# A change to a kernel

A Trainium2 kernel in raw Bass. Each change is traced through the code before it is run; then its result is given, and at the end why.

## The inputs

The reference program's inputs, by name, type and shape:

~~~text
x: float32 [1, 256, 256]
ctx_768: float32 [1, 4096, 192]
L0_xattn_prompt: float32 [1, 64, 256]
L0_xattn_w_prompt: float32 [256, 192]
L0_xattn_w_img: float32 [256, 192]
L0_xattn_w_q: float32 [256, 512]
L0_xattn_w_k: float32 [192, 512]
L0_xattn_w_v: float32 [192, 512]
L0_xattn_w_out: float32 [512, 256]
L0_xattn_b_out: float32 [256]
L0_attn_Wq_down: float32 [256, 1024]
L0_attn_Wk_down: float32 [256, 1024]
L0_attn_Wv_down: float32 [256, 1024]
L0_attn_Wq_up_c: float32 [64, 8]
L0_attn_Wq_up_e: float32 [64, 8]
L0_attn_Wk_up_c: float32 [64, 8]
L0_attn_Wk_up_e: float32 [64, 8]
L0_attn_Wv_up: float32 [64, 16]
L0_attn_Wc: float32 [256, 256]
L0_ffn_gate_w: float32 [256, 8]
L0_ffn_base_wgu: float32 [256, 1408]
L0_ffn_base_wd: float32 [704, 256]
L0_ffn_exp_wgu: float32 [8, 256, 1408]
L0_ffn_exp_wd: float32 [8, 704, 256]
~~~

## The kernel

This version passes the check below. Parts that the changes do not touch are left out, as marked.

~~~python
import math
from contextlib import ExitStack
import numpy as np
import concourse.bass as bass
from concourse import mybir
F32 = mybir.dt.float32
F32R = mybir.dt.float32r
ALU = mybir.AluOpType
ACT = mybir.ActivationFunctionType
AX_X = mybir.AxisListType.X
P = 128
T, C = 256, 256
TT, CC = T // P, C // P
D_CTX = 192
REST = D_CTX - P
N_CTX, N_PROMPT = 4096, 64
KEYS = N_CTX + N_PROMPT + T
JT = (KEYS + P - 1) // P
CHUNK = 512
NCH = (KEYS + CHUNK - 1) // CHUNK
XH, XD = 8, 64
PAIRS = XH // 2
AH, AL, AD = 16, 64, 16
AG = AH // 4
WPAD = C + 16
E, I = 8, 704
IFULL, ITAIL = I // P, I % P
ICH = IFULL + 1
EPS = 1e-5
NEG = -1e30
def keys_of(c):
    return min(CHUNK, KEYS - c * CHUNK)
def tiles_of(c):
    return range(4 * c, min(4 * c + 4, JT))
def rows_of(jt):
    return min(P, KEYS - jt * P)
def place(p, c):
    return p * NCH + (c if p == 0 else (c + 1) % NCH)
RAW = ((0, 1), (1, 2), (2, 4), (4, 6), (6, 8))
KEYS_AT = {0: NCH - 1} | {4 * c + 3: c for c in range(NCH - 1)}
LOOKS_AT = {}
# ... lines 42 to 45 left out
LAG = 3
VG = [(_jt, min(_jt + 2, JT)) for _jt in range(0, JT, 2)]
def values_at(n):
    g, odd = divmod(n - JT - LAG - 2, 2)
    return g if not odd and 0 <= g < len(VG) else None
def rope_tables():
    half = AD // 2
# ... lines 53 to 57 left out
    for r in range(4):
# ... lines 59 to 61 left out
        tab[swapped, :T] = sin.T * np.tile(np.float32([-1, 1]), half // 2)[:, None]
# ... lines 63 to 66 left out
def perceiver(nc, x, ctxT, promptT, w_prompt, w_img, w_q, w_k, w_v, w_out, b_out, wdT, ups, w_c,
              gate_w, base_wgu, base_wd, exp_wgu, exp_wd, rope, out):
    with ExitStack() as stack:
        sem_of = {}
        def sem(name):
            sem_of[name] = stack.enter_context(nc.semaphore(name))
            return sem_of[name]
        top = [0]
        def at(name, shape, dt, offset=None):
            size = int(np.prod(shape[1:])) * 4
            if offset is None:
                offset = base + top[0]
                top[0] += (size + 31) // 32 * 32
            return nc.alloc_sbuf_tensor_at(name, shape, dt, offset=offset)
        def psum(name):
            return stack.enter_context(nc.psum_tensor(name, [P, 512], F32))
        base = (nc.sbuf_base + 31) // 32 * 32
        ks_at = base + top[0]
        ks = at("ks", [P, 2, N_CTX], F32R)
        v_at = base + top[0]
        v = at("v", [P, JT, 4 * XD], F32)
        c_at = base + top[0]
        c1h = at("c1h", [P, KEYS], F32R)
        c1l = at("c1l", [P, KEYS], F32R)
        cr = at("cr", [P, KEYS], F32R)
        ks8 = at("ks8", [P, 2, 2, KEYS - N_CTX], F32R)
        qs_at = base + top[0]
        qh = at("qh", [P, XH, T], F32R)
        ql = at("ql", [P, XH, T], F32R)
        wk1h, wk1l, wkrh, wkrl = (at(n, [P, 512], F32R) for n in ("wk1h", "wk1l", "wkrh", "wkrl"))
        wv_at = base + top[0]
        wv1h, wv1l, wvrh, wvrl = (at(n, [P, 512], F32R) for n in ("wv1h", "wv1l", "wvrh", "wvrl"))
        weff = {n: at("weff_" + n, [P, CC, AH * 32], F32) for n in ("q", "k")}
        weff["v"] = at("weff_v", [P, CC, C], F32)
        ident_at = base + top[0]
        ident = at("ident", [P, P], F32)
        mask = at("mask", [P, 2 * P], F32)
        ones = at("ones", [P, P], F32)
        onesr = at("onesr", [P, P], F32R)
        gsel = at("gsel", [P, XD], F32)
        RING = 8
        ering_at = base + top[0]
        ering = at("ering", [P, RING, 512], F32)
        mb_at = base + top[0]
        mb = at("mb", [P, 2, 512], F32)
        xn = at("xn", [P, TT, C], F32, mb_at)
        xnT = at("xnT", [P, CC, T], F32, mb_at + TT * C * 4)
        diag = at("diag", [P, 512], F32R)
        den = at("den", [P, 512], F32)
        pvs = at("pvs", [P, T], F32)
        rden = at("rden", [P, T], F32)
        ot_at = base + top[0]
        ot = at("ot", [P, PAIRS, T], F32)
        xs = at("xs", [P, TT, C], F32)
        bb = at("bb", [P, C], F32)
        mx = at("mx", [P, 4, NCH], F32)
        m4 = at("m4", [P, 2, 4], F32)
        st = at("st", [P, TT, 6], F32)
        ag = at("ag", [P, TT, 2], F32)
        sd = at("sd", [P, TT], F32)
        rs = at("rs", [P, TT], F32)
        epst = at("epst", [P, 1], F32)
        spare = at("spare", [P, 1], F32)
        iota8 = at("iota8", [P, E], F32)
        gatew = at("gatew", [P, CC, E], F32)
        bdq = at("bdq", [P, 2, 32], F32)
        bdk = at("bdk", [P, 2, 32], F32)
        bdv = at("bdv", [P, 2, AD], F32)
        assert base + top[0] <= nc.sbuf_usable_end, (base + top[0], nc.sbuf_usable_end)
        wdt_s = at("wdt_s", [P, 3, 8, C], F32, ering_at)
        assert ering_at + 3 * 8 * C * 4 <= ot_at
        stage = [ks_at]
        def staged(name, shape):
            stage[0] += int(np.prod(shape[1:])) * 4
            assert stage[0] <= v_at
            return at(name, shape, F32, stage[0] - int(np.prod(shape[1:])) * 4)
        wq = staged("wq", [P, CC, XH * XD])
        xn0 = staged("xn0", [P, TT, C])
        wraw = staged("wraw", [P, 4, 512])
        wimg = at("wimg", [P, CC, D_CTX], F32, v_at + 8 * 2 * CHUNK * 4)
        wprm = at("wprm", [P, CC, D_CTX], F32, v_at + 8 * 2 * CHUNK * 4 + CC * D_CTX * 4)
        assert 8 * 2 * CHUNK * 4 + 2 * CC * D_CTX * 4 <= JT * 4 * XD * 4
        xnT0 = at("xnT0", [P, CC, T], F32, ot_at)
        prm = at("prm", [P, CC, N_PROMPT], F32, ot_at + CC * T * 4)
        assert CC * (T + N_PROMPT) <= PAIRS * T
        wout = at("wout", [P, PAIRS, C], F32, wv_at)
        raw = at("raw", [P, 8, 2, CHUNK], F32, v_at)
        SLOT = (CC * 2 * I + ICH * C) * 4
        s2_at = ks_at + 4 * SLOT
        assert c_at <= s2_at and s2_at + (3 * 2048 + AH * 3 * P) * 4 <= qs_at
        s2 = at("s2", [P, 3, 2048], F32, s2_at)
        pt = at("pt", [P, AH, 3 * P], F32, s2_at + 3 * 2048 * 4)
# ... lines 159 to 163 left out
        identr = at("identr", [P, P], F32R, qs_at + 30208)
        q2m = at("q2m", [P, 4, AG, T], F32, ering_at)
        v2 = at("v2", [P, TT, WPAD], F32, qs_at + 16384)
        wc = at("wc", [P, AG, C], F32, qs_at + 18560)
# ... lines 168 to 175 left out
        NSLOT = 4
# ... lines 177 to 180 left out
        def expert_buffer(name, shape, dt=F32R):
            ffn[0] += int(np.prod(shape[1:])) * 4
            assert ffn[0] <= ident_at
            return at(name, shape, dt, ffn[0] - int(np.prod(shape[1:])) * 4)
# ... lines 185 to 212 left out
        bank = [psum(f"bank{i}") for i in range(8)]
        ST, PJ, PR, PV, DEN = bank[0:3], bank[3], bank[4:6], bank[6], bank[7]
        XT = PR
        x_in, wdt_in, up_in, qw_in, cw_in, kw_in, vw_in, misc_in = (sem(n) for n in (
            "x_in", "wdt_in", "up_in", "qw_in", "cw_in", "kw_in", "vw_in", "misc_in"))
# ... lines 218 to 222 left out
        const_ready, bd_zero, bd_ready = sem("const_ready"), sem("bd_zero"), sem("bd_ready")
        fold_done, fold_out = sem("fold_done"), sem("fold_out")
        ln_ready, sd_ready, xn_ready, xt_done, xt_ready = (
            sem("ln_ready"), sem("sd_ready"), sem("xn_ready"), sem("xt_done"), sem("xt_ready"))
        dchain = sem("dchain")
# ... lines 228 to 230 left out
        chi, c1lo, c1lo8, crlo = sem("chi"), sem("c1lo"), sem("c1lo8"), sem("crlo")
# ... lines 232 to 239 left out
        den_out, pv_out, db_done, ot_ready = sem("den_out"), sem("pv_out"), sem("db_done"), sem("ot_ready")
        xo_done, xb_ready = sem("xo_done"), sem("xb_ready")
        kb_done, k2_ready = sem("kb_done"), sem("k2_ready")
        qk_done, qk_ready, v2_done, v2_ready = sem("qk_done"), sem("qk_ready"), sem("v2_done"), sem("v2_ready")
        s2_done, nb2_ready, p2_ready = sem("s2_done"), sem("nb2_ready"), sem("p2_ready")
        q2_ready, q2m_zero, q2m_ready, mask_ready = sem("q2_ready"), sem("q2m_zero"), sem("q2m_ready"), sem("mask_ready")
        rdx_ready, rt_done, rt_ready = sem("rdx_ready"), sem("rt_done"), sem("rt_ready")
        tp_done, tpa, tpd = sem("tp_done"), sem("tpa"), sem("tpd")
        y2_done, y2_ready, o2_done = sem("y2_done"), sem("y2_ready"), sem("o2_done")
        lg_done, ex_ready, ng_ready, cw_ready = sem("lg_done"), sem("ex_ready"), sem("ng_ready"), sem("cw_ready")
        gu_done, sg_ready, hid_ready, yd_done, acc_ready = (
            sem("gu_done"), sem("sg_ready"), sem("hid_ready"), sem("yd_done"), sem("acc_ready"))
        xh_ready, xl_ready, xt1_ready = sem("xh_ready"), sem("xl_ready"), sem("xt1_ready")
        guh, gul, wdh, wdl = sem("guh"), sem("gul"), sem("wdh"), sem("wdl")
        block = stack.enter_context(nc.Block())
        st_at, st_free = {}, []
        def takes(what, release, count):
            st_at[what] = len(st_free)
            st_free.append((release, count))
        for g in range(len(VG)):
            takes(("values", 0, g), vp_out, g + 1)
        for i in range(3):
            takes(("fold", i), fold_out, i + 1)
        for n in range(PAIRS * JT):
            takes(("scores", n), mid_ready, n + 1)
            if values_at(n) is not None:
                takes(("values", 1, values_at(n)), vp_out, len(VG) + values_at(n) + 1)
            if n % JT == LAG + 1 and n > JT:
                takes(("den", n // JT - 1), dsp_ready, n // JT)
        takes(("den", PAIRS - 1), ot_ready, PAIRS)
        def st_bank(*what):
            return ST[st_at[what] % 3]
        def key_cols(p, h, rows, lo, hi):
            if lo >= N_CTX:
                return ks8[rows, p % 2, h, lo - N_CTX:hi - N_CTX]
            return ks[rows, h, lo:hi]
        QP = (PV, DEN)
        def of_head(q, i, h):
            return q[:, 4 * i:4 * i + 4, :].rearrange("p (a two) t -> p a two t", two=2)[:, :, h, :]
        def quads(n):
            return n // JT * ((JT + 3) // 4) + n % JT // 4 + 1
        ALL = slice(0, P)
        LOOK_ORDER = [(c, k) for j in sorted(LOOKS_AT) for c, k in LOOKS_AT[j]]
        def looked(p, c, k):
            return 4 * NCH * p + (4 * c + k if p == 0 else LOOK_ORDER.index((c, k)))
        def expert(e):
            return (base_wgu, base_wd) if e == 0 else (exp_wgu[e - 1], exp_wd[e - 1])
        def GU(n):
            return bank[n % 6]
        def Y(e, tt):
            return bank[6 + (e + (tt if e == E else 0)) % 2][:, tt * C:(tt + 1) * C]
        def gate_up_pieces(e, main, tail):
            raw = wgu[e % NSLOT]
            return ((raw[:, :, 0:2 * P], main[e % 2][:, :, 0:2 * P]),
                    (raw[:, :, 2 * P:IFULL * P], main[e % 2][:, :, 2 * P:IFULL * P]),
                    (raw[:, :, IFULL * P:I], tail[e % 2][:, :, :]))
        def pt_dst(i):
            return pt[:, :, :].rearrange("p h k -> p (h k)")[:, 512 * i:512 * i + 512]
        @block.sync
        def _(sp):
            sp.dma_start(xs[:, :, :], x.rearrange("(t p) c -> p t c", p=P)).then_inc(x_in, 16)
            sp.dma_start(wq[:, :, :], w_q.rearrange("(a p) n -> p a n", p=P)).then_inc(qw_in, 16)
            def context_in(i):
                a, b = RAW[i]
                for part in range(2):
                    rows = P if part == 0 else REST
                    sp.dma_start(raw[0:rows, a:b, part, :],
                                 ctxT[part * P:part * P + rows, a * CHUNK:b * CHUNK].rearrange(
                                     "p (c k) -> p c k", k=CHUNK)).then_inc(raw_in[i], 16)
            def key_value_weights(i, w, arrived):
                sp.dma_start(wraw[:, 2 * i, :], w[0:P, :]).then_inc(arrived, 16)
                for half in range(2):
                    sp.dma_start(wraw[64 * half:64 * half + REST, 2 * i + 1, :], w[P:D_CTX, :]).then_inc(arrived, 16)
# ... lines 313 to 322 left out
            for h in range(2):
# ... lines 324 to 326 left out
                for n, bd in ((0, bdq), (1, bdk)):
                    sp.dma_start(bd[rows, h, 0:8], ups[2 * n]).then_inc(up_in, 16)
                    sp.dma_start(bd[rows, h, 8:16], ups[2 * n + 1]).then_inc(up_in, 16)
                sp.dma_start(bdv[rows, h, :], ups[4]).then_inc(up_in, 16)
            for n in range(3):
                sp.dma_start(wdt_s[:, n, :, :], wdT[n].rearrange("(k p) c -> p k c", p=P)).then_inc(wdt_in, 16)
            sp.dma_start(bb[:, :], b_out.rearrange("(a c) -> a c", a=1).broadcast_to([P, C])).then_inc(misc_in, 16)
            sp.dma_start(gatew[:, :, :], gate_w.rearrange("(a p) e -> p a e", p=P)).then_inc(misc_in, 16)
            sp.wait_ge(vp_out, 2 * len(VG))
            sp.dma_start(wout[:, :, :], w_out.rearrange("(a p) c -> p a c", p=P)).then_inc(wout_in, 16)
            for e in range(E + 1):
                s = e % NSLOT
# ... lines 339 to 355 left out
        def _(pool):
            pool.memset(ident[:], 0.0).then_inc(const_ready, 1)
            pool.memset(mask[:], 0.0).then_inc(const_ready, 1)
            pool.memset(ones[:], 1.0).then_inc(const_ready, 1)
# ... lines 360 to 388 left out
        CONST = 6 + E
        @block.scalar
        def _(act):
            def ln_root(n):
                for tt in range(TT):
                    act.wait_ge(ln_ready, TT * n + tt + 1)
                    act.activation(sd[:, tt:tt + 1], ag[:, tt, 1:2], ACT.Sqrt, bias=epst[:, 0:1]).then_inc(sd_ready, 1)
            def load_table(function):
                act.activation(spare[:, :], epst[:, :], function)
            def xt_copy(n, ct, xnT):
                act.wait_ge(xt_done, CC * n + ct + 1)
                act.activation(xnT[:, ct, :], XT[ct][:, 0:T], ACT.Copy).then_inc(xt_ready, 1)
            act.wait_ge(const_ready, CONST)
            ln_root(0)
            xt_copy(0, 0, xnT0)
            xt_copy(0, 1, xnT0)
            def weights_hi(i):
                act.wait_ge((kw_in, vw_in)[i], 48)
                for k, w in enumerate(((wk1h, wkrh), (wv1h, wvrh))[i]):
                    act.activation(w[:, :], wraw[:, 2 * i + k, :], ACT.Copy).then_inc(whi, 1)
            def queries_hi(i):
                act.wait_ge(qp_done, i + 1)
                for h in range(2):
                    for half in range(2):
                        rows, to = slice(64 * h, 64 * h + 64), slice(64 * half, 64 * half + 64)
                        act.activation(of_head(qh, i, h)[to], QP[i][rows, :].rearrange("p (a t) -> p a t", a=2),
                                       ACT.Copy).then_inc(qh_ready, 1)
            def context_hi(c):
                cols = slice(c * CHUNK, c * CHUNK + keys_of(c))
                if c < NCH - 1:
                    act.wait_ge(raw_in[[a <= c < b for a, b in RAW].index(True)], 32)
                    first, rest = raw[:, c, 0, :], raw[0:REST, c, 1, :]
                else:
                    act.wait_ge(xc_done, 1)
                    first, rest = PV[:, 0:keys_of(c)], DEN[0:REST, 0:keys_of(c)]
                act.activation(c1h[:, cols], first, ACT.Copy).then_inc(chi, 1)
                act.activation(cr[0:REST, cols], rest, ACT.Copy).then_inc(chi, 1)
            weights_hi(0)
            queries_hi(0)
            context_hi(0)
            weights_hi(1)
            def values_out(half, g):
                a, b = VG[g]
                act.wait_ge(vp_done, half * len(VG) + g + 1)
                if half == 0:
                    c = min(a // 4, NCH - 2)
                    act.wait_ge(crlo, c + 1)
                    act.wait_ge(c1lo, c + 1)
                ps = st_bank("values", half, g)
                r = rows_of(b - 1)
                act.activation(v[0:r, a:b, :], ps[0:r, 0:256 * (b - a)].rearrange("p (j d) -> p j d", d=4 * XD),
                               ACT.Copy).then_inc(vp_out, 1)
            def keys_hi(p, c, h):
                w = keys_of(c)
                rows = slice(64 * h, 64 * h + 64)
                act.wait_ge(kp_done, place(p, c) + 1)
                act.activation(key_cols(p, h, rows, c * CHUNK, c * CHUNK + w), PJ[rows, 0:w], ACT.Copy).then_inc(khi, 1)
            def mb_copy(p):
                act.wait_ge(mb_done, p + 1)
                if p >= 2:
                    act.wait_ge(mid_ready, JT * (p - 1))
                act.activation(mb[:, p % 2, :], PR[0][:, :], ACT.Copy).then_inc(mb_ready, 1)
            for c in range(NCH):
                if c + 1 < NCH:
                    context_hi(c + 1)
                if c == 1:
                    queries_hi(1)
                keys_hi(0, c, 0)
                keys_hi(0, c, 1)
                for g in range(2 * c, min(2 * c + 2, len(VG))):
                    values_out(0, g)
            for i, (nm, ct) in enumerate((("q", 0), ("q", 1), ("k", 0), ("k", 1))):
                ps = st_bank("fold", i) if i < 3 else PV
                act.wait_ge(fold_done, i + 1)
                act.activation(weff[nm][:, ct, :], ps[:, :], ACT.Copy).then_inc(fold_out, 1)
            act.wait_ge(fold_done, 5)
            act.activation(weff["v"][:, :, 0:C], DEN[:, :].rearrange("p (a m) -> p a m", a=CC), ACT.Copy).then_inc(fold_out, 1)
            mb_copy(0)
            def exp_tile(n):
                r = rows_of(n % JT)
                act.wait_ge(mid_ready, n + 1)
                e = ering[0:r, n % RING, :]
                act.activation(e, e, ACT.Exp, scale=XD ** -0.5).then_inc(e_ready, 1)
            def sums_out(p):
                act.wait_ge(pv_done, JT * (p + 1))
                if p:
                    act.wait_ge(ot_ready, p)
                act.activation(pvs[:, :], PV[:, 0:T], ACT.Copy).then_inc(pv_out, 1)
            for n in range(PAIRS * JT):
                p, j = divmod(n, JT)
                ahead = p + 1 < PAIRS
                if j == 0 and p:
# ... lines 481 to 493 left out
                if j == LAG + 1 and p:
                    act.wait_ge(db_done, p)
                    act.activation(rden[:, :], st_bank("den", p - 1)[:, 0:T], ACT.Copy).then_inc(dsp_ready, 1)
            sums_out(PAIRS - 1)
            def gate_up_hi(e, k):
                if k == 0:
                    act.wait_ge(ffn_in[e % NSLOT], 64 * (e // NSLOT + 1))
                    if e >= 2:
                        act.wait_ge(gu_done, ICH * (e - 1))
                raw, part = gate_up_pieces(e, gu_h, gt_h)[k]
                act.activation(part, raw, ACT.Copy).then_inc(guh, 1)
            load_table(ACT.Sqrt)
            act.wait_ge(pv_done, PAIRS * JT)
            for m, src in ((mask4[:, :, :], mask[:, P:2 * P].rearrange("p (a k) -> p a k", a=1).broadcast_to([P, 4, P])),
                           (mask2[:, :, :], mask[:, :].rearrange("p (a k) -> p a k", a=1).broadcast_to([P, 2, 2 * P])),
                           (identr[:, :], ident[:, :])):
                act.activation(m, src, ACT.Copy).then_inc(mask_ready, 1)
            ln_root(1)
            xt_copy(1, 0, xnT)
            load_table(ACT.Exp)
            for i in range(2):
                act.wait_ge(kb_done, i + 1)
                act.activation(k2[:, 2 * i:2 * i + 2, :], bank[5 + i][:, :].rearrange("p (g t) -> p g t", g=2),
                               ACT.Copy).then_inc(k2_ready, 1)
            act.wait_ge(qk_ready, 4)
            act.wait_ge(q2m_zero, 4)
            for r in (1, 3):
                act.activation(q2m[32 * r:32 * r + 32, r, :, :], q2[32 * r:32 * r + 32, :, :], ACT.Copy).then_inc(q2m_ready, 1)
            act.wait_ge(v2_done, 1)
            act.activation(v2[:, :, 0:C], bank[4][:, :].rearrange("p (t c) -> p t c", t=TT), ACT.Copy).then_inc(v2_ready, 1)
            for b in range(12):
                heads, w = heads_of(b)
# ... lines 526 to 532 left out
            for i in TP_BY_ACT:
                act.wait_ge(tp_done, i + 1)
                act.activation(pt_dst(i), bank[TP_BANK[i]][:, :], ACT.Copy).then_inc(tpa, 1)
            gate_up_hi(0, 0)
            gate_up_hi(0, 1)
            for half in range(2):
                act.wait_ge(rt_done, half + 1)
                act.activation(rt2[:, 2 * half:2 * half + 2, :], bank[2 + half][:, :].rearrange("p (g t) -> p g t", g=2),
                               ACT.Copy).then_inc(rt_ready, 1)
            load_table(ACT.Sqrt)
            gate_up_hi(0, 2)
            ln_root(2)
            for ct in range(CC):
                act.wait_ge(xt_done, 2 * CC + ct + 1)
                act.activation(xh[:, ct, :], XT[ct][:, 0:T], ACT.Copy).then_inc(xh_ready, 1)
            load_table(ACT.Silu)
            for ct in range(CC):
                act.wait_ge(xl_ready, ct + 1)
                xt_copy(2, ct, xnT)
            for e in range(E + 1):
                for i in range(ICH):
# ... lines 554 to 561 left out
                    if i == (3 if e < E else 0):
                        if e >= 2:
                            act.wait_ge(yd_done, TT * (e - 1))
                        act.activation(wd_h[e % 2][:, :, :], wd[e % NSLOT][:, :, :], ACT.Copy).then_inc(wdh, 1)
                    if e == 1 and i == 4:
                        act.wait_ge(ng_ready, 1)
# ... lines 568 to 570 left out
        def _(dve):
            chain = [0]
            def link(ins):
                chain[0] += 1
                ins.then_inc(dchain, 1)
                dve.wait_ge(dchain, chain[0])
            def layernorm(n, src, xn, added=None, added_done=None):
                for tt in range(TT):
                    if added:
                        dve.wait_ge(added_done, tt + 1)
                        link(dve.tensor_tensor(src[:, tt, :], added[tt][:, 0:C], src[:, tt, :], ALU.add))
                    link(dve.bn_stats(st[:, tt, :], src[:, tt, :]))
                    dve.bn_aggr(ag[:, tt, :], st[:, tt, :]).then_inc(ln_ready, 1)
                for tt in range(TT):
                    dve.wait_ge(sd_ready, TT * n + tt + 1)
                    link(dve.reciprocal(rs[:, tt:tt + 1], sd[:, tt:tt + 1]))
                    dve.tensor_scalar(xn[:, tt, :], src[:, tt, :], ag[:, tt, 0:1], rs[:, tt:tt + 1],
                                      ALU.subtract, ALU.mult).then_inc(xn_ready, 1)
            for bd in (bdq, bdk, bdv):
                dve.memset(bd[:], 0.0).then_inc(bd_zero, 1)
            link(dve.memset(gsel[:, :], 0.0))
            for r in range(4):
# ... lines 593 to 595 left out
            def weights_lo(i):
                for k, (w, h) in enumerate((((wk1l, wk1h), (wkrl, wkrh)), ((wv1l, wv1h), (wvrl, wvrh)))[i]):
                    dve.wait_ge(whi, 2 * i + k + 1)
                    dve.tensor_tensor(w[:, :], wraw[:, 2 * i + k, :], h[:, :].bitcast(F32), ALU.subtract).then_inc(wlo, 1)
            def queries_lo(i, k):
                h, half = divmod(k, 2)
                rows, to = slice(64 * h, 64 * h + 64), slice(64 * half, 64 * half + 64)
                dve.wait_ge(qh_ready, 4 * i + 4)
                dve.tensor_tensor(of_head(ql, i, h)[to], QP[i][rows, :].rearrange("p (a t) -> p a t", a=2),
                                  of_head(qh, i, h)[rows].bitcast(F32), ALU.subtract).then_inc(ql_ready, 1)
            def context_lo(c):
                w = keys_of(c)
                cols = slice(c * CHUNK, c * CHUNK + w)
                dve.wait_ge(chi, 2 * c + 2)
                rest = raw[0:REST, c, 1, :] if c < NCH - 1 else DEN[0:REST, 0:w]
                dve.tensor_tensor(cr[REST:P, cols], rest, cr[0:REST, cols].bitcast(F32), ALU.subtract).then_inc(crlo, 1)
                if c == NCH - 1:
                    dve.tensor_tensor(c1l[:, cols], PV[:, 0:w], c1h[:, cols].bitcast(F32), ALU.subtract).then_inc(c1lo8, 1)
            weights_lo(0)
            context_lo(0)
            weights_lo(1)
            def keys_lo(p, c, h):
                w = keys_of(c)
                rows, other = slice(64 * h, 64 * h + 64), slice(64 - 64 * h, 128 - 64 * h)
                lo, hi = c * CHUNK, c * CHUNK + w
                dve.wait_ge(khi, 2 * place(p, c) + h + 1)
                dve.tensor_tensor(key_cols(p, h, other, lo, hi), PJ[rows, 0:w],
                                  key_cols(p, h, rows, lo, hi).bitcast(F32), ALU.subtract).then_inc(klo, 1)
            def look_max(p, c, k):
                dve.wait_ge(pr_done, looked(p, c, k) + 1)
                dve.tensor_reduce(mx[:, k, c:c + 1], PR[k % 2][:, 0:keys_of(c)], AX_X, ALU.max).then_inc(pr_max, 1)
            def pair_max(p):
                dve.wait_ge(pr_max, 4 * NCH * (p + 1))
                link(dve.tensor_reduce(m4[:, p % 2, :], mx[:, :, :], AX_X, ALU.max))
                if p:
                    dve.wait_ge(mb_done, p)
                else:
                    dve.wait_ge(fold_done, 5)
                for k in range(4):
                    dve.tensor_scalar(diag[:, k * P:(k + 1) * P], ident[:, :], m4[:, p % 2, k:k + 1], None,
                                      ALU.mult).then_inc(dg_ready, 1)
            def up_projections():
                dve.wait_ge(const_ready, CONST)
                dve.wait_ge(up_in, 16 * 10)
                for bd in (bdq, bdk):
                    for k in range(2):
                        dst = bd[:, :, 16:24].rearrange("p h (m two) -> p h m two", two=2)
                        src = bd[:, :, 8:16].rearrange("p h (m two) -> p h m two", two=2)
                        dve.tensor_copy(dst[:, :, :, k], src[:, :, :, 1 - k]).then_inc(bd_ready, 1)
                dve.tensor_copy(onesr[:, :], ones[:, :]).then_inc(gsel_ready, 1)
            for c in range(NCH):
                if c + 1 < NCH:
                    context_lo(c + 1)
                if c < 2:
                    for k in range(2 * c, 2 * c + 2):
                        queries_lo(0, k)
                elif c < 6:
                    queries_lo(1, c - 2)
                keys_lo(0, c, 0)
                keys_lo(0, c, 1)
                if c >= 1:
                    for k in range(4):
                        look_max(0, c - 1, k)
            up_projections()
            for k in range(4):
                look_max(0, NCH - 1, k)
            pair_max(0)
            dve.wait_ge(misc_in, 32)
            dve.wait_ge(xn_ready, TT)
            for tt in range(TT):
                link(dve.tensor_tensor(xs[:, tt, :], xs[:, tt, :], bb[:, :], ALU.add))
            def sub_tile(n):
                p, jt = divmod(n, JT)
                r = rows_of(jt)
                dve.wait_ge(st_done, n + 1)
                if jt == 0:
                    dve.wait_ge(mb_ready, p + 1)
                if n >= RING:
                    dve.wait_ge(quad_done, quads(n - RING))
                dve.tensor_tensor(ering[0:r, n % RING, :], st_bank("scores", n)[0:r, :], mb[0:r, p % 2, :],
                                  ALU.subtract).then_inc(mid_ready, 1)
            def den_copy(p):
                dve.wait_ge(quad_done, quads(JT * (p + 1) - 1))
                if p:
                    dve.wait_ge(db_done, p)
                dve.tensor_copy(den[:, :], DEN[:, :]).then_inc(den_out, 1)
            def invert(p, part):
                if part == 0:
                    dve.wait_ge(dsp_ready, p + 1)
                q = slice(part * T // 4, (part + 1) * T // 4)
                ins = dve.reciprocal(rden[:, q], rden[:, q])
                if part < 3:
                    ins.then_inc(rden_ready, 1)
                else:
                    link(ins)
                    dve.wait_ge(rden_ready, 3 * (p + 1))
                    dve.wait_ge(pv_out, p + 1)
                    dve.tensor_tensor(ot[:, p, :], pvs[:, :], rden[:, :], ALU.mult).then_inc(ot_ready, 1)
            def normalise_last():
                p = PAIRS - 1
                dve.wait_ge(db_done, p + 1)
                for tt in range(TT):
                    q = slice(tt * P, (tt + 1) * P)
                    link(dve.reciprocal(rden[:, q], st_bank("den", p)[:, q]))
                    if tt == 0:
                        dve.wait_ge(pv_out, p + 1)
                    dve.tensor_tensor(ot[:, p, q], pvs[:, q], rden[:, q], ALU.mult).then_inc(ot_ready, 1)
            for n in range(PAIRS * JT):
                p, j = divmod(n, JT)
                sub_tile(n)
                if p + 1 < PAIRS:
                    if j in (1, 2):
                        keys_lo(p + 1, NCH - 1, j - 1)
                    if j and j % 4 == 0:
                        keys_lo(p + 1, j // 4 - 1, 0)
                    if j == 32 or (j > 4 and j % 4 == 1 and j < 32):
                        keys_lo(p + 1, (j - 1) // 4 - 1 if j < 32 else NCH - 2, 1)
                    for c, k in LOOKS_AT.get(j, ()):
                        look_max(p + 1, c, k)
                if j == LAG - 1 and p:
                    den_copy(p - 1)
                if p and LAG + 2 <= j < LAG + 6:
                    invert(p - 1, j - LAG - 2)
                if j == JT - 1 and p + 1 < PAIRS:
                    pair_max(p + 1)
            den_copy(PAIRS - 1)
            normalise_last()
            layernorm(1, xs, xn, added=(PJ, bank[0]), added_done=xo_done)
            dve.wait_ge(xt_done, 2 * CC)
            dve.tensor_copy(xnT[:, 1, :], XT[1][:, 0:T]).then_inc(xt1_ready, 1)
            dve.wait_ge(tab_in, 16)
            for i in range(4):
                dve.wait_ge(qk_done, i + 1)
                table = tab[:, 0:T].rearrange("p (g t) -> p g t", g=1).broadcast_to([P, 2, T])
                dve.tensor_tensor((kb if i < 2 else q2)[:, 2 * (i % 2):2 * (i % 2) + 2, :],
                                  bank[i][:, :].rearrange("p (g t) -> p g t", g=2), table, ALU.mult).then_inc(qk_ready, 1)
            dve.wait_ge(qk_ready, 4)
            dve.wait_ge(q2m_zero, 4)
            for r in (0, 2):
                dve.tensor_copy(q2m[32 * r:32 * r + 32, r, :, :], q2[32 * r:32 * r + 32, :, :]).then_inc(q2_ready, 1)
            def gate_up_lo(e, k):
                dve.wait_ge(guh, 3 * e + k + 1)
                if k == 0 and e >= 2:
                    dve.wait_ge(gu_done, ICH * (e - 1))
                raw, part = gate_up_pieces(e, gu_l, gt_l)[k]
                dve.tensor_tensor(part, raw, gate_up_pieces(e, gu_h, gt_h)[k][1].bitcast(F32),
                                  ALU.subtract).then_inc(gul, 1)
            def bank_maxima(b):
                heads, w = heads_of(b)
                o, n = first_of(b), len(heads)
                dve.wait_ge(s2_done, b + 1)
                link(dve.tensor_reduce(mx2[:, o:o + n], bank[S2_BANK[b]][:, :].rearrange("p (h k) -> p h k", k=w), AX_X, ALU.max))
                dve.tensor_scalar(nb2[:, o:o + n], mx2[:, o:o + n], -AD ** -0.5, None, ALU.mult).then_inc(nb2_ready, 1)
            def transposed_out(i):
                dve.wait_ge(tp_done, i + 1)
                dve.tensor_copy(pt_dst(i), bank[TP_BANK[i]][:, :]).then_inc(tpd, 1)
            def reciprocals(rd):
                dve.wait_ge(p2_ready, 4 * rd + 4)
                o, n, qt, g0 = ((0, 4, 0, 0), (16, 2, 1, 0), (24, 2, 1, 2))[rd]
                link(dve.reciprocal(rd2[:, o:o + 4 * n], dn2[:, o:o + 4 * n]))
                for g in range(n):
                    src = rd2[:, o:o + 4 * n].rearrange("p (r g a) -> p g r a", r=4, a=1)[:, g, :, :].broadcast_to([P, 4, 32])
                    dve.tensor_copy(rdx[:, qt, g0 + g, :, :], src).then_inc(rdx_ready, 1)
# ... lines 759 to 779 left out
            def router_logits():
                dve.wait_ge(lg_done, 1)
                link(dve.tensor_copy(lg[:, :, :], bank[7][:, 0:TT * E].rearrange("p (t e) -> p t e", t=TT)))
                for tt in range(TT):
                    link(dve.max(t8[:, tt, :], lg[:, tt, :]))
                dve.tensor_scalar(ng[:, :], t8[:, :, 0], -1.0, None, ALU.mult).then_inc(ng_ready, 1)
# ... lines 786 to 817 left out
            def add_expert(e):
                if e:
                    dve.wait_ge(acc_ready, TT * e)
                for tt in range(TT):
                    dve.wait_ge(yd_done, TT * e + (tt + 1 if e == E else TT))
                    y = Y(e, tt)
                    if e == 0:
                        dve.tensor_tensor(acc[:, tt, :], y, xs[:, tt, :], ALU.add).then_inc(acc_ready, 1)
                    else:
                        dve.scalar_tensor_tensor(out=acc[:, tt, :], in0=y, scalar=cw[:, tt, e - 1:e],
                                                 in1=acc[:, tt, :], op0=ALU.mult, op1=ALU.add).then_inc(acc_ready, 1)
# ... lines 829 to 842 left out
        def _(pe):
            mm = pe.matmul
            def transposed(n, xn):
                for tt in range(TT):
                    pe.wait_ge(xn_ready, TT * n + tt + 1)
                    for ct in range(CC):
                        ins = pe.transpose(XT[ct][:, tt * P:(tt + 1) * P], xn[:, tt, ct * P:(ct + 1) * P], ident[:, :])
                        if tt == TT - 1:
                            ins.then_inc(xt_done, 1)
# ... lines 852 to 861 left out
            def last_context():
                pe.wait_ge(ql_ready, 8)
                pe.wait_ge(cw_in, 48)
                for ps, lo, n in ((PV, 0, P), (DEN, P, REST)):
                    for o, w, rhs, width in ((0, wprm, prm, N_PROMPT), (N_PROMPT, wimg, xnT0, T)):
                        for ct in range(CC):
                            ins = mm(ps[0:n, o:o + width], w[:, ct, lo:lo + n], rhs[:, ct, :],
                                     start=(ct == 0), stop=(ct == CC - 1))
                ins.then_inc(xc_done, 1)
            def st_wait(*what):
                i = st_at[what]
                if i >= 3:
                    pe.wait_ge(*st_free[i - 3])
            def values(half, g):
                a, b = VG[g]
                st_wait("values", half, g)
                ps = st_bank("values", half, g)
                cols = slice(half * 4 * XD, (half + 1) * 4 * XD)
                for jt in range(a, b):
# ... lines 881 to 883 left out
                    terms = ((c1h, wv1h), (c1h, wv1l), (c1l, wv1h), (cr, wvrh), (cr, wvrl))
                    for t, (s, w) in enumerate(terms):
                        ins = mm(o, s[:, keys], w[:, cols], start=(t == 0), stop=(t == len(terms) - 1))
                ins.then_inc(vp_done, 1)
            def keys(p, c):
                w = keys_of(c)
                chunk = slice(c * CHUNK, c * CHUNK + w)
                cols = slice(p * P, (p + 1) * P)
                if place(p, c):
                    pe.wait_ge(khi, 2 * place(p, c))
                    pe.wait_ge(klo, 2 * place(p, c))
                terms = ((wk1h, c1h), (wk1h, c1l), (wk1l, c1h), (wkrh, cr), (wkrl, cr))
                for t, (s, m) in enumerate(terms):
                    ins = mm(PJ[:, 0:w], s[:, cols], m[:, chunk], start=(t == 0), stop=(t == len(terms) - 1))
                ins.then_inc(kp_done, 1)
            def look(p, c, k):
                h, qt = divmod(k, 2)
                i = looked(p, c, k)
                pe.wait_ge(khi, 2 * place(p, c) + h + 1)
                pe.wait_ge(klo, 2 * place(p, c) + h + 1)
                if i >= 2:
                    pe.wait_ge(pr_max, i - 1)
                if p and i == 4 * NCH * p:
                    pe.wait_ge(mb_ready, p)
                mm(PR[k % 2][:, 0:keys_of(c)], qh[:, 2 * p + h, qt * P:(qt + 1) * P],
                   key_cols(p, h, ALL, c * CHUNK, c * CHUNK + keys_of(c)), start=True, stop=True).then_inc(pr_done, 1)
            def spread_max(p):
                pe.wait_ge(dg_ready, 4 * (p + 1))
                mm(PR[0][:, :], onesr[:, :], diag[:, :], start=True, stop=True).then_inc(mb_done, 1)
            def fold():
                pe.wait_ge(bd_ready, 4)
                pe.wait_ge(wdt_in, 48)
                for w, bd in ((0, bdq), (1, bdk)):
                    for ct in range(CC):
                        i = 2 * w + ct
                        if i < 3:
                            st_wait("fold", i)
                        else:
                            pe.wait_ge(c1lo8, 1)
                        ps = st_bank("fold", i) if i < 3 else PV
                        for k in range(8):
                            ins = mm(ps[:, 64 * k:64 * k + 64], wdt_s[:, w, k, ct * P:(ct + 1) * P],
                                     bd[:, :, :].rearrange("p h d -> p (h d)"), start=True, stop=True)
                        ins.then_inc(fold_done, 1)
                for ct in range(CC):
                    for k in range(8):
                        ins = mm(DEN[:, ct * C + 32 * k:ct * C + 32 * k + 32], wdt_s[:, 2, k, ct * P:(ct + 1) * P],
                                 bdv[:, :, :].rearrange("p h d -> p (h d)"), start=True, stop=True)
                ins.then_inc(fold_done, 1)
            pe.wait_ge(wlo, 2)
            for c in range(NCH):
                if c == NCH - 2:
                    last_context()
                pe.wait_ge(crlo, c + 1)
                if c < NCH - 1:
                    pe.wait_ge(c1lo, c + 1)
                else:
                    pe.wait_ge(c1lo8, 1)
                keys(0, c)
                if c == 0:
                    pe.wait_ge(wlo, 4)
                else:
                    if c == 1:
                        pe.wait_ge(qh_ready, 4)
                    look(0, c - 1, 0)
                values(0, 2 * c)
                if c >= 1:
                    look(0, c - 1, 1)
                if 2 * c + 1 < len(VG):
                    values(0, 2 * c + 1)
                if c >= 1:
                    look(0, c - 1, 2)
                    look(0, c - 1, 3)
            pe.wait_ge(gsel_ready, 5)
            fold()
            for k in range(4):
                look(0, NCH - 1, k)
            spread_max(0)
            pe.wait_ge(vp_out, len(VG))
            pe.wait_ge(fold_out, 5)
            def scores(n):
                p, jt = divmod(n, JT)
                r = rows_of(jt)
                st_wait("scores", n)
                for h in range(2):
                    o = st_bank("scores", n)[0:r, h * T:(h + 1) * T]
                    kt = key_cols(p, h, ALL, jt * P, jt * P + r)
                    mm(o, kt, qh[:, 2 * p + h, :], start=True, stop=False)
                    ins = mm(o, kt, ql[:, 2 * p + h, :], start=False, stop=True)
                ins.then_inc(st_done, 1)
            def attend(n):
                p, jt = divmod(n, JT)
                r = rows_of(jt)
                pe.wait_ge(e_ready, n + 1)
                if jt == 0 and p:
# ... lines 979 to 982 left out
                for h in range(2):
                    d0 = (p % 2) * P + h * XD
                    ins = mm(PV[64 * h:64 * h + 64, 0:T], v[0:r, jt, d0:d0 + XD], e[:, h * T:(h + 1) * T],
                             start=(jt == 0), stop=(jt == JT - 1))
                ins.then_inc(pv_done, 1)
# ... lines 988 to 995 left out
            def spread_den(p):
                st_wait("den", p)
                pe.wait_ge(den_out, p + 1)
                for h in range(2):
                    ins = mm(st_bank("den", p)[64 * h:64 * h + 64, 0:T], gsel[:, :], den[:, h * T:(h + 1) * T],
                             start=True, stop=True)
                ins.then_inc(db_done, 1)
            for n in range(PAIRS * JT):
                p, j = divmod(n, JT)
                scores(n)
                if values_at(n) is not None:
# ... lines 1007 to 1010 left out
                    if j in KEYS_AT:
                        keys(p + 1, KEYS_AT[j])
                    for c, k in LOOKS_AT.get(j, ()):
                        look(p + 1, c, k)
                if j == 0 and p:
                    spread_max(p)
                if n >= LAG:
                    attend(n - LAG)
            for n in range(PAIRS * JT - LAG, PAIRS * JT):
                attend(n)
            spread_den(PAIRS - 1)
            pe.wait_ge(wout_in, 16)
            for tt in range(TT):
                for p in range(PAIRS):
                    pe.wait_ge(ot_ready, p + 1 if p + 1 < PAIRS else PAIRS + tt)
                    ins = mm((PJ, bank[0])[tt][:, 0:C], ot[:, p, tt * P:(tt + 1) * P], wout[:, p, :],
                             start=(p == 0), stop=(p == PAIRS - 1))
                ins.then_inc(xo_done, 1)
            transposed(1, xn)
            pe.wait_ge(xt_ready, CC + 1)
            pe.wait_ge(xt1_ready, 1)
            for i, (nm, g0) in enumerate((("k", 0), ("k", 2), ("q", 0), ("q", 2))):
                for g in (g0, g0 + 1):
                    for ct in range(CC):
                        ins = mm(bank[i][:, (g - g0) * T:(g - g0 + 1) * T], weff[nm][:, ct, g * P:(g + 1) * P], xnT[:, ct, :],
                                 start=(ct == 0), stop=(ct == CC - 1))
                ins.then_inc(qk_done, 1)
            for i in range(2):
                pe.wait_ge(qk_ready, i + 1)
                mm(bank[5 + i][:, :], tab[:, T:T + P], kb[:, 2 * i:2 * i + 2, :].rearrange("p g t -> p (g t)"),
                   start=True, stop=True).then_inc(kb_done, 1)
            for tt in range(TT):
                for ct in range(CC):
                    ins = mm(bank[4][:, tt * C:(tt + 1) * C], xnT[:, ct, tt * P:(tt + 1) * P], weff["v"][:, ct, 0:C],
                             start=(ct == 0), stop=(ct == CC - 1))
            ins.then_inc(v2_done, 1)
# ... lines 1047 to 1049 left out
            for b in range(12):
                heads, w = heads_of(b)
                r, qt = b % 4, 0 if b < 4 else 1
                if b < 4:
                    pe.wait_ge(*((q2_ready, r // 2 + 1) if r % 2 == 0 else (q2m_ready, r // 2 + 1)))
                elif b < 8:
                    pe.wait_ge(v2_ready, 1)
                else:
# ... lines 1058 to 1065 left out
            def copied_out(b):
                by_act = sum(i <= b for i in TP_BY_ACT)
                if by_act:
                    pe.wait_ge(tpa, by_act)
                pe.wait_ge(tpd, b + 1 - by_act)
            def transpose_bank(b):
                pe.wait_ge(p2_ready, (b if b >= 4 else b + 4) + 1)
                if 4 <= b < 8:
                    pe.wait_ge(p2_ready, b + 4 + 1)
                if b >= 8:
                    copied_out(b - 8)
                for i in range(4):
                    ins = pe.transpose(bank[TP_BANK[b]][:, i * P:(i + 1) * P],
                                       s2[:, b // 4, (b % 4) * 512 + i * P:(b % 4) * 512 + (i + 1) * P], ident[:, :])
                ins.then_inc(tp_done, 1)
            def spread_reciprocals(half):
                pe.wait_ge(rdx_ready, (6, 8)[half])
                for g in (2 * half, 2 * half + 1):
                    for qt in range(TT):
                        ins = mm(bank[2 + half][:, (g % 2) * T + qt * P:(g % 2) * T + (qt + 1) * P],
                                 rdx[:, qt, g, :, :].rearrange("p r a -> p (r a)"), ident[:, :], start=True, stop=True)
                ins.then_inc(rt_done, 1)
# ... lines 1088 to 1178 left out
TP_BY_ACT = (3, 5, 7, 9, 11)
TP_BANK = [4 + b for b in range(4)] + [b for b in range(4)] + [4 + b for b in range(4)]
def heads_of(b):
    gs, w = (((0, 1, 2, 3), P), ((0, 1), 2 * P), ((2, 3), 2 * P))[b // 4]
    return [4 * g + b % 4 for g in gs], w
def first_of(b):
    return (0, 16, 24)[b // 4] + (b % 4) * len(heads_of(b)[0])
BLOCK_AT = {}
# ... lines 1187 to 1190 left out
def kernel(**inputs):
# ... lines 1192 to 1209 left out
    ap = {k: nc.dram_tensor(k, a.shape, F32, kind="ExternalInput").ap() for k, a in arrays.items()}
    out = nc.dram_tensor("out", (T, C), F32, kind="ExternalOutput").ap()
# ... lines 1212 to 1217 left out
~~~

## The check

Each version is built for the chip and then run in the instruction-level simulator with its race detector on. The run must end, and the outputs must be finite and agree with the reference within bounds. A version can fail by a data race, a semaphore race, a deadlock, NaN or inf, wrong values, a read of memory that it has not written, or a refusal by the build. The simulator fills memory that was never written with NaN and refuses most reads of bytes that still belong to an earlier tile.

## Change 1, to the kernel above

~~~diff
--- before.py
+++ after.py
@@ -111,10 +111,11 @@
         mb = at("mb", [P, 2, 512], F32)
         xn = at("xn", [P, TT, C], F32, mb_at)
         xnT = at("xnT", [P, CC, T], F32, mb_at + TT * C * 4)
-        diag = at("diag", [P, 512], F32R)
         den = at("den", [P, 512], F32)
         pvs = at("pvs", [P, T], F32)
         rden = at("rden", [P, T], F32)
+        diag_at = base + top[0]
+        diag = at("diag", [P, 512], F32R)
         ot_at = base + top[0]
         ot = at("ot", [P, PAIRS, T], F32)
         xs = at("xs", [P, TT, C], F32)
@@ -134,7 +135,7 @@
         bdv = at("bdv", [P, 2, AD], F32)
         assert base + top[0] <= nc.sbuf_usable_end, (base + top[0], nc.sbuf_usable_end)
         wdt_s = at("wdt_s", [P, 3, 8, C], F32, ering_at)
-        assert ering_at + 3 * 8 * C * 4 <= ot_at
+        assert ering_at + 3 * 8 * C * 4 <= diag_at
         stage = [ks_at]
         def staged(name, shape):
             stage[0] += int(np.prod(shape[1:])) * 4
@@ -258,7 +259,7 @@
             st_free.append((release, count))
         for g in range(len(VG)):
             takes(("values", 0, g), vp_out, g + 1)
-        for i in range(3):
+        for i in range(10):
             takes(("fold", i), fold_out, i + 1)
         for n in range(PAIRS * JT):
             takes(("scores", n), mid_ready, n + 1)
@@ -457,12 +458,15 @@
                 keys_hi(0, c, 1)
                 for g in range(2 * c, min(2 * c + 2, len(VG))):
                     values_out(0, g)
-            for i, (nm, ct) in enumerate((("q", 0), ("q", 1), ("k", 0), ("k", 1))):
-                ps = st_bank("fold", i) if i < 3 else PV
+            for i in range(5):
+                w, half = divmod(i, 2)
                 act.wait_ge(fold_done, i + 1)
-                act.activation(weff[nm][:, ct, :], ps[:, :], ACT.Copy).then_inc(fold_out, 1)
-            act.wait_ge(fold_done, 5)
-            act.activation(weff["v"][:, :, 0:C], DEN[:, :].rearrange("p (a m) -> p a m", a=CC), ACT.Copy).then_inc(fold_out, 1)
+                act.activation(wdt_s[:, w, 2 * half:2 * half + 2, :], st_bank("fold", i)[:, :].rearrange("p (g c) -> p g c", g=2),
+                               ACT.Copy).then_inc(fold_out, 1)
+            for i, dst in enumerate((weff["q"][:, 0, :], weff["q"][:, 1, :], weff["k"][:, 0, :], weff["k"][:, 1, :],
+                                     weff["v"][:, :, :].rearrange("p a c -> p (a c)"))):
+                act.wait_ge(fold_done, 5 + i + 1)
+                act.activation(dst, st_bank("fold", 5 + i)[:, :], ACT.Copy).then_inc(fold_out, 1)
             mb_copy(0)
             def exp_tile(n):
                 r = rows_of(n % JT)
@@ -629,8 +633,6 @@
                 link(dve.tensor_reduce(m4[:, p % 2, :], mx[:, :, :], AX_X, ALU.max))
                 if p:
                     dve.wait_ge(mb_done, p)
-                else:
-                    dve.wait_ge(fold_done, 5)
                 for k in range(4):
                     dve.tensor_scalar(diag[:, k * P:(k + 1) * P], ident[:, :], m4[:, p % 2, k:k + 1], None,
                                       ALU.mult).then_inc(dg_ready, 1)
@@ -651,12 +653,15 @@
                         queries_lo(0, k)
                 elif c < 6:
                     queries_lo(1, c - 2)
+                elif c == 6:
+                    up_projections()
+                if c >= 1:
+                    look_max(0, c - 1, 0)
                 keys_lo(0, c, 0)
                 keys_lo(0, c, 1)
                 if c >= 1:
-                    for k in range(4):
+                    for k in range(1, 4):
                         look_max(0, c - 1, k)
-            up_projections()
             for k in range(4):
                 look_max(0, NCH - 1, k)
             pair_max(0)
@@ -670,6 +675,8 @@
                 dve.wait_ge(st_done, n + 1)
                 if jt == 0:
                     dve.wait_ge(mb_ready, p + 1)
+                if n == 0:
+                    dve.wait_ge(fold_done, 10)
                 if n >= RING:
                     dve.wait_ge(quad_done, quads(n - RING))
                 dve.tensor_tensor(ering[0:r, n % RING, :], st_bank("scores", n)[0:r, :], mb[0:r, p % 2, :],
@@ -910,25 +917,27 @@
             def spread_max(p):
                 pe.wait_ge(dg_ready, 4 * (p + 1))
                 mm(PR[0][:, :], onesr[:, :], diag[:, :], start=True, stop=True).then_inc(mb_done, 1)
-            def fold():
-                pe.wait_ge(bd_ready, 4)
-                pe.wait_ge(wdt_in, 48)
-                for w, bd in ((0, bdq), (1, bdk)):
-                    for ct in range(CC):
-                        i = 2 * w + ct
-                        if i < 3:
-                            st_wait("fold", i)
-                        else:
-                            pe.wait_ge(c1lo8, 1)
-                        ps = st_bank("fold", i) if i < 3 else PV
-                        for k in range(8):
-                            ins = mm(ps[:, 64 * k:64 * k + 64], wdt_s[:, w, k, ct * P:(ct + 1) * P],
-                                     bd[:, :, :].rearrange("p h d -> p (h d)"), start=True, stop=True)
-                        ins.then_inc(fold_done, 1)
-                for ct in range(CC):
+            def fold(i):
+                if i == 0:
+                    pe.wait_ge(bd_ready, 4)
+                    pe.wait_ge(wdt_in, 48)
+                st_wait("fold", i)
+                ps = st_bank("fold", i)
+                if i < 4:
+                    w, half = divmod(i, 2)
+                    for k in range(4 * half, 4 * half + 4):
+                        o = ps[64 * (k % 2):64 * (k % 2) + 64, (k // 2 % 2) * C:(k // 2 % 2 + 1) * C]
+                        ins = mm(o, (bdq, bdk)[w][:, :, :].rearrange("p h d -> p (h d)"), wdt_s[:, w, k, :], start=True, stop=True)
+                elif i == 4:
                     for k in range(8):
-                        ins = mm(DEN[:, ct * C + 32 * k:ct * C + 32 * k + 32], wdt_s[:, 2, k, ct * P:(ct + 1) * P],
-                                 bdv[:, :, :].rearrange("p h d -> p (h d)"), start=True, stop=True)
+                        o = ps[32 * (k % 4):32 * (k % 4) + 32, (k // 4) * C:(k // 4 + 1) * C]
+                        ins = mm(o, bdv[:, :, :].rearrange("p h d -> p (h d)"), wdt_s[:, 2, k, :], start=True, stop=True)
+                else:
+                    w, ct = divmod(i - 5, 2)
+                    pe.wait_ge(fold_out, (2, 2, 4, 4, 5)[i - 5])
+                    for b in range(4):
+                        g, c = (b, ct) if i < 9 else (b % 2, b // 2)
+                        ins = pe.transpose(ps[:, b * P:(b + 1) * P], wdt_s[:, w, g, c * P:(c + 1) * P], ident[:, :])
                 ins.then_inc(fold_done, 1)
             pe.wait_ge(wlo, 2)
             for c in range(NCH):
@@ -955,12 +964,15 @@
                     look(0, c - 1, 2)
                     look(0, c - 1, 3)
             pe.wait_ge(gsel_ready, 5)
-            fold()
             for k in range(4):
                 look(0, NCH - 1, k)
+                fold(k)
+            fold(4)
             spread_max(0)
+            for i in range(5, 10):
+                fold(i)
             pe.wait_ge(vp_out, len(VG))
-            pe.wait_ge(fold_out, 5)
+            pe.wait_ge(fold_out, 10)
             def scores(n):
                 p, jt = divmod(n, JT)
                 r = rows_of(jt)
~~~

### Trace

1. Hunks in order.
- `diag` moves behind `rden`; `diag_at` is new.
- The `wdt_s` bound becomes `<= diag_at`.
- `takes(("fold", i), ...)` runs 10 times instead of 3, so every later `st_at` index grows by 7.
- ACT: five copies go from ST banks back into `wdt_s`, then five copies go into `weff`; `fold_out` ends at 10.
- DVE `pair_max`: the wait on `fold_done` 5 goes.
- DVE loop: `up_projections()` moves to c == 6, and `look_max(0, c-1, 0)` moves before `keys_lo`.
- `sub_tile(0)` gains `wait_ge(fold_done, 10)`.
- PE `fold(i)`: matmuls with bd stationary for 0 to 4, transposes for 5 to 9.
- PE tail: folds interleave with looks; the wait is now `fold_out` 10.

2. Space. From `ering_at`: ering 16384 bytes, mb 4096 (20480), den 2048 (22528), pvs 1024 (23552), rden 1024 (24576). `wdt_s` is 3*8*256*4 = 24576, so the assert holds with equality. `diag` no longer overlaps `wdt_s`, and the total is unchanged.

3. Does losing `fold_done` 5 in `pair_max` expose diag? That wait protected `wdt_s` bytes which diag shared. With diag at +24576 nothing is shared, so the new address closes it. The other overlaid users include ering (guarded by `fold_done` 10 in `sub_tile(0)`), mb (`mb_copy(0)` follows the ACT wait for `fold_done` 10), and den, pvs and rden, all written only after attention has begun.

4. Fold values. i=0: k=0..3, out = bdq.T @ wdt, 64 rows by 256 columns, at rows 64*(k%2) and columns (k//2%2)*256. ACT stores these as `wdt_s[:, 0, 0:2, :]`, so slot g = k//2 has row 64*(k%2)+j. Transposing slot b, columns c*128 onward, puts row index 64k+j at column b*128+row, which is the old layout of `weff`. i=4: rows 32*(k%4), columns (k//4)*256; transpose 9 takes g=b%2, c=b//2, giving column c*256+g*128+row, the old v layout. The output starts 0, 32, 64, 96 are legal column tiles. All matmuls are start-and-stop, so clearing of written bits loses no sum.

5. Does the write-back clobber unread weights? Copy 0 writes k slots 0,1 after fold(0), which read 0..3; fold(1) reads 4..7. Copy 1 writes slots 2,3, already read by fold(0). Copy 4 writes w=2 slots after fold(4) read all eight. Transposes wait `fold_out` 2,2,4,4,5, matching the producers. No hazard.

6. Slots and deadlock. KEYS = 4416, JT = 35, VG has 18 groups. fold i has index 18+i and bank i%3. fold(0) waits `vp_out` 16; fold(3) waits `fold_out` 1; fold(5) waits 3; fold(9) waits 7. ACT reaches these copies after its c loop, whose last waits are `vp_done` already issued ahead of the folds. `spread_max(0)` needs `dg_ready` 4, which DVE gives after the four looks. No cycle.

7. DVE reorder. At c=1 DVE waits `pr_done` 1 before `keys_lo(0,1,0)`. PE issues keys(0,1), then `look(0,0,0)`, needing khi/klo of chunk 0 and `qh_ready` 4, none of which depends on `keys_lo(0,1,*)`. At c=8 the same look needs only chunk 7. `up_projections()` waits on constants and `up_in`, produced by Pool and SP; the SP lines that order those loads are partly left out. No printed cycle.

8. PV and DEN are no longer used by fold; the removed `c1lo8` wait still exists before `keys(0, 8)`, ahead of any attend on PE. The middle lines of attend are left out.

9. The index shift of 7 is 1 modulo 3, so each later ST user changes bank. Does anything name an ST bank directly? PE's output projection does: `mm((PJ, bank[0])[tt][:, 0:C], ...)`, with `ST = bank[0:3]`. The last ST occupant is `("den", PAIRS - 1)`. Its old index: 18 + 3 + 140 scores + 18 second-half values (n = 40 to 74, all in range) + 3 dens = 182, and 182 % 3 = 2, that is bank 2. New index: 189, and 189 % 3 = 0, that is bank 0. The collision is new.

10. Is bank 0 free when the projection writes it? DVE's `normalise_last` runs, for tt=0, a reciprocal of `st_bank("den", p)[:, 0:128]`, then the product with `ot_ready` going from 3 to 4. For tt=1 it then reads `st_bank("den", p)[:, 128:256]`, and its product raises `ot_ready` to 5.

PE: for tt=0, waits 1, 2, 3, 4, writing PJ. For tt=1, p=0 the wait is `ot_ready` 1, already met, and PE writes `bank[0][:, 0:256]` with start=True. Only at p=3 does it wait for 5. So the first three tt=1 matmuls need only `ot_ready` 4, the signal DVE gives before its reciprocal of columns 128 to 255.

11. Does another wait order them? PE's others before this point are `wout_in` and those in `spread_den`, which precede the DVE reads. `st_free` holds `(ot_ready, PAIRS)` for that den, but no later `takes` uses it, and a count of 4 would not cover the second read anyway. So a TensorE write and a VectorE read touch the same bytes of one bank unordered. The Trainium skill's PSUM page says two engines on one bank and quadrant at once collide, and that the hardware does not arbitrate.

12. Weighing. The folds, transposes, overlays and earlier waits hold. The fault expected first is the unordered pair in bank 0: `normalise_last`'s second reciprocal against the tt=1 projection matmuls. Being absent from the wait graph on every schedule, it should be caught by the race detector; wrong values would be its other form. The forecast is a data race.

Verdict before the run: it fails with a data race (chance of passing: 4 in 100).

### Result

The version failed with a data race.

~~~text
PsumBankConflict: PSUM bank conflict (core 0): PE WRITE(bank0) and the earlier DVE READ(bank0) both use PSUM bank 0, partitions 0-31, and nothing orders them: the earlier instruction is DVE instruction #443 and engine PE is only synchronized with DVE instructions through #442.
Prior Instruction I-2292 : DVE Reciprocal out=[dt.float32@rden_79_set+128:[[256, 128], [1, 128]]] in=[dt.float32@bank0_set+128:[[512, 128], [1, 128]]]  update:S[dchain]++1
Current Instruction I-5569 :  PE Matmult wait:S[ot_ready]>=1 out=[dt.float32@bank0_set:[[512, 128], [1, 256]]] in=[dt.float32@wout_105_set:[[1024, 128], [1, 256]], dt.float32@ot_81_set+128:[[1024, 128], [1, 128]]] start_tensor_calc=True stop_tensor_calc=False tile_size=(128, 128) tile_position=(0, 0) 
~~~

## Trying a fix

Steps 9 to 11 hold. DVE #443, I-2292, reads bank0 from column 128; PE I-5569, tt=1, p=0, waits only for `ot_ready` 1, and PE knows DVE through #442. The projection needs an idle bank: bank 1, whose last tile, scores(138), `e_ready` 139 already releases.

~~~diff
--- before.py
+++ after.py
@@ -728,5 +728,5 @@
             den_copy(PAIRS - 1)
             normalise_last()
-            layernorm(1, xs, xn, added=(PJ, bank[0]), added_done=xo_done)
+            layernorm(1, xs, xn, added=(PJ, bank[1]), added_done=xo_done)
             dve.wait_ge(xt_done, 2 * CC)
             dve.tensor_copy(xnT[:, 1, :], XT[1][:, 0:T]).then_inc(xt1_ready, 1)
@@ -1036,5 +1036,5 @@
                 for p in range(PAIRS):
                     pe.wait_ge(ot_ready, p + 1 if p + 1 < PAIRS else PAIRS + tt)
-                    ins = mm((PJ, bank[0])[tt][:, 0:C], ot[:, p, tt * P:(tt + 1) * P], wout[:, p, :],
+                    ins = mm((PJ, bank[1])[tt][:, 0:C], ot[:, p, tt * P:(tt + 1) * P], wout[:, p, :],
                              start=(p == 0), stop=(p == PAIRS - 1))
                 ins.then_inc(xo_done, 1)
~~~

The last den stays in bank 0 while the projection writes bank 1. Scores(138) has index 187, thus bank 1, and PE passed `e_ready` 139 in attend. The later `qk_done` matmuls reuse banks 0 and 1 only after `xn_ready`, which follows all DVE reads. No semaphore count or space changes. The risk left is a fault in unprinted lines or wrong fold values, which the first run could not show; the layouts agree on recount. Chance of passing: 93 in 100.

The patched version passed the check.

The run confirms that the fault is cured: the race is gone, no second fault shows and the outputs agree; the patched version was not run on a chip. Bank 1 needs no added wait, so the first three tt=1 matmuls may still overlap the second reciprocal, now in another bank. Nothing of the change is given up. The bank is still fixed by hand, so another shift in the `takes` order could bring the clash back.

## Why change 1 failed

The rule is in the message and in the Trainium skill's PSUM page: a TensorE write and a VectorE read of one bank and quadrant must be ordered. Before the change no wait gave that order either; the lines were protected only because the last den tile lay in bank 2. By that page a chip does not arbitrate: an overlap raises PSUM_COLLISION and can corrupt data. A chip run is harmed when they overlap (not run).

The trace in hindsight. The forecast was right, by the true cause. Steps 9 to 11 decided it, and their arithmetic recounts correctly. The fold layout, the write-back order and the moved DVE work (steps 4 to 7) are supported by the patched version's pass in the simulator, since it keeps them all. Step 7 leaned on left-out SP lines and step 8 on the left-out part of attend; that pass shows no fault there. The trace named no second fault.

To carry over. When a change adds entries to a rotating bank schedule, recompute modulo the bank count where the last occupants land, and compare that with code that names one of those banks directly. Check that its wait covers the last use of that bank by another engine, not just an earlier partial signal.
